# A change to a kernel

A Trainium2 kernel in Tile for eight cores. Each change is traced through the code before it is run; then its result is given, and at the end why.

## The inputs

From the reference program:

~~~python
kernel_name = 'mk_adaln_d1_jaxref_r4_9f0040'
_drawn_inputs = setup_float32
def setup_float32(seed: int=0):
    np.random.seed(seed)
    _w = jnp.asarray
    def _L0_attn_setup():
        import jax, jax.numpy as jnp
        import numpy as np
        D_INNER = 256
        STATE = 16
        DT_RANK = 64
        def _combine(carry, nxt):
            a1, b1 = carry
            a2, b2 = nxt
            return (a1 * a2, a2 * b1 + b2)
        key = jax.random.key(0)
        k_u, k_x, k_dt, k_b = jax.random.split(key, 4)
        u = jax.random.normal(k_u, (2, 512, D_INNER), dtype=jnp.float32)
        A_log = jnp.broadcast_to(jnp.log(jnp.arange(1, STATE + 1, dtype=jnp.float32))[None, :], (D_INNER, STATE))
        W_x = jax.random.normal(k_x, (DT_RANK + 2 * STATE, D_INNER), dtype=jnp.float32) * 0.02
        W_dt = jax.random.normal(k_dt, (D_INNER, DT_RANK), dtype=jnp.float32) * 0.02
        dt_init = jnp.exp(jax.random.uniform(k_b, (D_INNER,), dtype=jnp.float32) * (np.log(0.1) - np.log(0.001)) + np.log(0.001))
        b_dt = dt_init + jnp.log(-jnp.expm1(-dt_init))
        D_param = jnp.ones((D_INNER,), dtype=jnp.float32)
        return {'u': u, 'A_log': A_log, 'W_x': W_x, 'W_dt': W_dt, 'b_dt': b_dt, 'D_param': D_param}
    _L0_attn_in = _L0_attn_setup()
    def _L0_ffn_setup():
        import jax, jax.numpy as jnp
        import numpy as np
        TOP_K = 2
        key = jax.random.key(0)
        k1, k2, k3 = jax.random.split(key, 3)
        B, S, H, E = (4, 512, 256, 8)
        hidden_states = jax.random.normal(k1, (B, S, H), dtype=jnp.float32)
        Wg = jax.random.normal(k2, (H, E), dtype=jnp.float32) * H ** (-0.5)
        We = jax.random.normal(k3, (E, H, H), dtype=jnp.float32) * H ** (-0.5)
        be = jnp.zeros((E, H), dtype=jnp.float32)
        return {'hidden_states': hidden_states, 'Wg': Wg, 'We': We, 'be': be}
    _L0_ffn_in = _L0_ffn_setup()
    _L0_c = _w((lambda *s: np.random.randn(*s).astype(np.float32) * 0.05)(8, 256))
    _L0_wmod = _w((lambda *s: np.random.randn(*s).astype(np.float32) * 0.05)(256, 6 * 256) * 256 ** (-0.5))
    _d = {'L0_attn_u': _L0_attn_in['u'], 'L0_attn_A_log': _L0_attn_in['A_log'], 'L0_attn_W_x': _L0_attn_in['W_x'], 'L0_attn_W_dt': _L0_attn_in['W_dt'], 'L0_attn_b_dt': _L0_attn_in['b_dt'], 'L0_attn_D_param': _L0_attn_in['D_param'], 'L0_ffn_Wg': _L0_ffn_in['Wg'], 'L0_ffn_We': _L0_ffn_in['We'], 'L0_ffn_be': _L0_ffn_in['be'], 'L0_c': _L0_c, 'L0_wmod': _L0_wmod}
    _x0 = _d['L0_attn_u']
    _d['L0_attn_u'] = jax.random.normal(jax.random.fold_in(jax.random.key(0), 1), (8, 1024, 256), dtype=_x0.dtype)
    del _x0
    return _d
def setup_float32(seed=0):
    import zlib
    import numpy as np
    out = dict(_drawn_inputs(seed))
    spreads = {'L0_attn_D_param': (1.0, 0.2), 'L0_ffn_be': (0.0, 0.448)}
    factors = {'L0_attn_A_log': 8.0, 'L0_attn_W_x': 5.976, 'L0_attn_W_dt': 8.0, 'L0_attn_b_dt': 7.774}
    for name, (base, spread) in spreads.items():
        noise = np.random.default_rng([zlib.crc32(name.encode()), seed]).standard_normal(out[name].shape)
        drawn = base * np.exp(spread * noise) if base else spread * noise
        out[name] = jnp.asarray(drawn.astype(out[name].dtype))
    for name, factor in factors.items():
        out[name] = (out[name] * factor).astype(out[name].dtype)
    return out
def setup_inputs():
    return {k: jnp.asarray(v).astype(jnp.bfloat16) for k, v in setup_float32(0).items()}
~~~

## The kernel

This version passes the check below.

~~~python
import concourse.bass as bass
import concourse.tile as tile
from concourse import mybir
F32 = mybir.dt.float32
BF = mybir.dt.bfloat16
A = mybir.ActivationFunctionType
O = mybir.AluOpType
PSUM = bass.MemoryType.PSUM
L, D, N, E = 1024, 256, 16, 8
NB = L // 128
CH = 256
NCH = L // CH
def input_shard_spec():
    return {
        "L0_attn_u": (("core_a", "core_b", "hbm"), None, None),
        "L0_c": (("core_a", "core_b", "hbm"), None),
    }
def kernel(tc, ins, outs):
    nc = tc.nc
    out = outs[0]
    V, G, S, T = nc.vector, nc.gpsimd, nc.scalar, nc.tensor
    u_d = ins["L0_attn_u"]
    dbl_dram = nc.dram_tensor("dbl_scratch", [32, L], BF)
    with (
        tc.tile_pool(name="const", bufs=1) as cp,
        tc.tile_pool(name="work", bufs=2) as wp,
        tc.tile_pool(name="wk1", bufs=1) as w1,
        tc.tile_pool(name="small", bufs=4) as sp,
        tc.tile_pool(name="pmm", bufs=3, space=PSUM) as pmm,
        tc.tile_pool(name="pacc", bufs=2, space=PSUM) as pacc,
        tc.tile_pool(name="pex", bufs=3, space=PSUM) as pex,
    ):
        ccol = cp.tile([128, 2], BF, name="ccol")
        nc.sync.dma_start(ccol[:], ins["L0_c"][0, :].rearrange("(k p) -> p k", p=128))
        x = cp.tile([128, NB, D], BF, name="x")
        nc.sync.dma_start(x[:], u_d[0, :, :].rearrange("(c p) d -> p c d", p=128))
        wmod = cp.tile([128, 2, 6 * D], BF, name="wmod")
        nc.scalar.dma_start(wmod[:], ins["L0_wmod"][:, :].rearrange("(k p) m -> p k m", p=128))
        wx = cp.tile([96, D], BF, name="wx")
        nc.sync.dma_start(wx[:], ins["L0_attn_W_x"][:, :])
        wdt = cp.tile([128, 2, 64], BF, name="wdt")
        nc.sync.dma_start(wdt[:], ins["L0_attn_W_dt"][:, :].rearrange("(k p) r -> p k r", p=128))
        bdt = cp.tile([128, 2], BF, name="bdt")
        nc.sync.dma_start(bdt[:], ins["L0_attn_b_dt"][:].rearrange("(k p) -> p k", p=128))
        dpar = cp.tile([128, 2], BF, name="dpar")
        nc.sync.dma_start(dpar[:], ins["L0_attn_D_param"][:].rearrange("(k p) -> p k", p=128))
        alog = cp.tile([128, 2, N], BF, name="alog")
        nc.sync.dma_start(alog[:], ins["L0_attn_A_log"][:, :].rearrange("(k p) n -> p k n", p=128))
        wg = cp.tile([128, 2, E], BF, name="wg")
        nc.scalar.dma_start(wg[:], ins["L0_ffn_Wg"][:, :].rearrange("(k p) e -> p k e", p=128))
        we = cp.tile([128, 2, E, D], BF, name="we")
        for k in range(2):
            nc.scalar.dma_start(
                we[:, k], ins["L0_ffn_We"][:, k * 128:(k + 1) * 128, :].rearrange("e p m -> p e m"))
        be = cp.tile([1, E, D], BF, name="be")
        nc.scalar.dma_start(be[:], ins["L0_ffn_be"][:, :].rearrange("(o e) m -> o e m", o=1))
        ones = cp.tile([128, 128], BF, name="ones")
        G.memset(ones[:], 1.0)
        ident = cp.tile([128, 128], BF, name="ident")
        G.affine_select(ident[:], ones[:], pattern=[[-1, 128]], compare_op=O.is_equal, fill=0.0,
                        base=0, channel_multiplier=1)
        eps = cp.tile([128, 1], F32, name="eps")
        V.memset(eps[:], 1e-5)
        sig = cp.tile([128, 2], F32, name="sig")
        S.activation(sig[:], ccol[:], A.Exp, scale=-1.0)
        V.tensor_scalar(sig[:], sig[:], 1.0, None, op0=O.add)
        V.reciprocal(sig[:], sig[:])
        sil = cp.tile([128, 2], F32, name="sil")
        V.tensor_tensor(sil[:], sig[:], ccol[:], op=O.mult)
        shl = cp.tile([128, 2, 2], BF, name="shl")
        V.tensor_copy(shl[:, :, 0], sil[:])
        V.tensor_tensor(shl[:, :, 1], sil[:], shl[:, :, 0], op=O.subtract)
        pm = pmm.tile([128, 10, 2], F32, name="pm", tag="pmm")
        for j in range(10):
            for k in range(2):
                T.matmul(pm[:, j, :], lhsT=wmod[:, k, j * 128:(j + 1) * 128], rhs=shl[:, k, :],
                         start=(k == 0), stop=(k == 1))
        mod2 = cp.tile([128, 10, 2], F32, name="mod2")
        V.tensor_copy(mod2[:], pm[:])
        mod = cp.tile([128, 5, 2], F32, name="mod")
        V.tensor_tensor(mod[:].rearrange("p a b -> p (a b)"), mod2[:, :, 0], mod2[:, :, 1], op=O.add)
        sa, sb = mod[:, 0], mod[:, 3]
        ca1 = cp.tile([128, 2], F32, name="ca1")
        V.tensor_scalar(ca1[:], mod[:, 1], 1.0, None, op0=O.add)
        cb1 = cp.tile([128, 2], F32, name="cb1")
        V.tensor_scalar(cb1[:], mod[:, 4], 1.0, None, op0=O.add)
        def clamp(dst, src, shape, nm):
            sg = cp.tile(shape, F32, name="sg" + nm)
            V.tensor_scalar(sg[:], src, 0.0, 2.0, op0=O.is_ge, op1=O.mult)
            V.tensor_scalar(sg[:], sg[:], -1.0, None, op0=O.add)
            ab = cp.tile(shape, F32, name="ab" + nm)
            V.tensor_tensor(ab[:], sg[:], src, op=O.mult)
            V.tensor_scalar(ab[:], ab[:], 0.25, None, op0=O.max)
            V.tensor_tensor(dst, ab[:], sg[:], op=O.mult)
        ga = cp.tile([128, 2], F32, name="ga")
        clamp(ga[:], mod[:, 2], [128, 2], "a")
        gaD = cp.tile([128, 2], F32, name="gaD")
        V.tensor_tensor(gaD[:], ga[:], dpar[:], op=O.mult)
        srep = cp.tile([128, 2, 2, 128], BF, name="srep")
        for k in range(2):
            for i in range(2):
                V.tensor_scalar(srep[:, k, i, :], ones[:], shl[:, k, i:i + 1], None, op0=O.mult)
        pg = pmm.tile([128, D], F32, name="pg", tag="pmm")
        for q in range(4):
            T.matmul(pg[:], lhsT=srep[:, q // 2, q % 2, :], rhs=wmod[:, q // 2, 5 * D:6 * D],
                     start=(q == 0), stop=(q == 3))
        gbm = cp.tile([128, D], F32, name="gbm")
        V.tensor_copy(gbm[:], pg[:])
        gb = cp.tile([128, D], F32, name="gb")
        clamp(gb[:], gbm[:], [128, D], "b")
        dga = cp.tile([128, 2, 128], BF, name="dga")
        dgD = cp.tile([128, 2, 128], BF, name="dgD")
        for k in range(2):
            V.tensor_scalar(dga[:, k], ident[:], ga[:, k:k + 1], None, op0=O.mult)
            V.tensor_scalar(dgD[:, k], ident[:], gaD[:, k:k + 1], None, op0=O.mult)
        weg = cp.tile([128, 2, E, D], BF, name="weg")
        for k in range(2):
            G.tensor_tensor(weg[:, k], we[:, k], gb[:, None, :].to_broadcast([128, E, D]), op=O.mult)
        sbb = cp.tile([128, 2], BF, name="sbb")
        V.tensor_copy(sbb[:], sb)
        beg = cp.tile([1, E, D], BF, name="beg")
        G.tensor_tensor(beg[:], be[:], gb[0:1, None, :].to_broadcast([1, E, D]), op=O.mult)
        brow = cp.tile([1, E, D], BF, name="brow")
        for g in range(4):
            pb = pex.tile([128, 2, D], F32, name="pb", tag="pex")
            for k in range(2):
                T.matmul(pb[0:1], lhsT=sbb[:, k:k + 1], rhs=weg[:, k, 2 * g:2 * g + 2, :],
                         start=(k == 0), stop=False)
            T.matmul(pb[0:1], lhsT=ones[0:1, 0:1], rhs=beg[0:1, 2 * g:2 * g + 2, :], start=False, stop=True)
            S.activation(brow[0:1, 2 * g:2 * g + 2, :], pb[0:1], A.Copy)
        plb = pmm.tile([1, E], F32, name="plb", tag="pmm")
        for k in range(2):
            T.matmul(plb[:], lhsT=sbb[:, k:k + 1], rhs=wg[:, k, :], start=(k == 0), stop=(k == 1))
        lbrow = cp.tile([1, E], BF, name="lbrow")
        V.tensor_copy(lbrow[:], plb[:])
        wes = cp.tile([128, 2, E, D], BF, name="wes")
        wgs = cp.tile([128, 2, E], BF, name="wgs")
        for k in range(2):
            G.tensor_scalar(wes[:, k].rearrange("p e m -> p (e m)"), weg[:, k].rearrange("p e m -> p (e m)"),
                            cb1[:, k:k + 1], 1.0, op0=O.mult, op1=O.mult)
            G.tensor_scalar(wgs[:, k], wg[:, k], cb1[:, k:k + 1], 1.0, op0=O.mult, op1=O.mult)
        An = cp.tile([128, 2, N], F32, name="An")
        S.activation(An[:], alog[:], A.Exp)
        V.tensor_scalar(An[:], An[:], -1.0, None, op0=O.mult)
        bdtf = cp.tile([128, 2], F32, name="bdtf")
        V.tensor_copy(bdtf[:], bdt[:])
        wxT = cp.tile([128, 2, 96], BF, name="wxT")
        wdtT = cp.tile([64, 2, 128], BF, name="wdtT")
        for k in range(2):
            pt = pmm.tile([128, 128], BF, name="ptw", tag="pmm")
            T.transpose(pt[:, :96], wx[:, k * 128:(k + 1) * 128], ident[:96, :96])
            V.tensor_copy(wxT[:, k], pt[:, :96])
            pt2 = pmm.tile([128, 128], BF, name="ptw2", tag="pmm")
            T.transpose(pt2[:64, :], wdt[:, k], ident[:])
            V.tensor_copy(wdtT[:, k], pt2[:64, :])
        mv = cp.tile([128, NB, 2], F32, name="mv")
        for c in range(NB):
            st = sp.tile([128, 6], F32, name="st")
            V.bn_stats(st[:], x[:, c])
            V.bn_aggr(mv[:, c], st[:])
        rs = cp.tile([128, NB], F32, name="rs")
        S.activation(rs[:], mv[:, :, 1], A.Ln, bias=eps[:])
        S.activation(rs[:], rs[:], A.Exp, scale=-0.5)
        xh = cp.tile([128, NB, D], BF, name="xh")
        uT = cp.tile([128, 2, L], BF, name="uT")
        for c in range(NB):
            V.tensor_scalar(xh[:, c], x[:, c], mv[:, c, 0:1], rs[:, c:c + 1], op0=O.subtract, op1=O.mult)
        for k in range(2):
            for g in range(2):
                pt = pmm.tile([128, 512], BF, name="pxt", tag="pmm")
                for c in range(4):
                    T.transpose(pt[:, c * 128:(c + 1) * 128], xh[:, g * 4 + c, k * 128:(k + 1) * 128], ident[:])
                S.activation(uT[:, k, g * 512:(g + 1) * 512], pt[:], A.Identity, scale=ca1[:, k:k + 1],
                             bias=sa[:, k:k + 1])
        dblT = cp.tile([96, L], BF, name="dblT")
        dt = cp.tile([128, 2, L], F32, name="dt")
        dtu = cp.tile([128, 2, L], BF, name="dtu")
        for g in range(2):
            pd = pmm.tile([96, 512], F32, name="pd", tag="pmm")
            sl = slice(g * 512, (g + 1) * 512)
            for k in range(2):
                T.matmul(pd[:], lhsT=wxT[:, k], rhs=uT[:, k, sl], start=(k == 0), stop=(k == 1))
            V.tensor_copy(dblT[:, sl], pd[:])
            nc.sync.dma_start(dbl_dram[:, sl], dblT[64:96, sl])
        for g in range(2):
            sl = slice(g * 512, (g + 1) * 512)
            for k in range(2):
                pt = pmm.tile([128, 512], F32, name="pdt", tag="pmm")
                T.matmul(pt[:], lhsT=wdtT[:, k], rhs=dblT[0:64, sl], start=True, stop=True)
                S.activation(dt[:, k, sl], pt[:], A.Softplus, bias=bdtf[:, k:k + 1])
                V.tensor_tensor(dtu[:, k, sl], dt[:, k, sl], uT[:, k, sl], op=O.mult)
        osb = cp.tile([128, NB, D], BF, name="osb")
        hprev = [None, None]
        for j in range(NCH):
            tsl = slice(j * CH, (j + 1) * CH)
            brep = wp.tile([128, N, CH], BF, name="brep")
            crep = w1.tile([128, N, CH], BF, name="crep")
            nc.sync.dma_start(brep[:], dbl_dram[0:16, tsl].unsqueeze(0).to_broadcast([128, N, CH]))
            nc.sync.dma_start(crep[:], dbl_dram[16:32, tsl].unsqueeze(0).to_broadcast([128, N, CH]))
            chs = []
            for k in range(2):
                a = wp.tile([128, N, CH], F32, name="a", tag="a")
                for n in range(N):
                    S.activation(a[:, n], dt[:, k, tsl], A.Exp, scale=An[:, k, n:n + 1])
                b = wp.tile([128, N, CH], BF, name="b", tag="b")
                V.tensor_tensor(b[:], brep[:], dtu[:, k, None, tsl].to_broadcast([128, N, CH]), op=O.mult)
                h = wp.tile([128, N, CH], BF, name="h", tag=f"h{k}")
                ch = h
                for n in range(N):
                    init = 0.0 if j == 0 else hprev[k][:, n:n + 1]
                    V.tensor_tensor_scan(out=h[:, n], data0=a[:, n], data1=b[:, n], initial=init,
                                         op0=O.mult, op1=O.add)
                hl = sp.tile([128, N], F32, name="hl", tag=f"hl{k}")
                V.tensor_copy(hl[:], h[:, :, CH - 1])
                for q in range(4):
                    G.tensor_tensor(ch[:, q * 4:q * 4 + 4], h[:, q * 4:q * 4 + 4], crep[:, q * 4:q * 4 + 4], op=O.mult)
                hprev[k] = hl
                chs.append(ch)
            for s in range(CH // 128):
                c = j * (CH // 128) + s
                lsl = slice(c * 128, (c + 1) * 128)
                acc = pacc.tile([128, D], F32, name="acc", tag="acc")
                T.matmul(acc[:], lhsT=ident[:], rhs=x[:, c], start=True, stop=False, skip_group_check=True)
                for k in range(2):
                    ksl = slice(k * 128, (k + 1) * 128)
                    T.matmul(acc[:, ksl], lhsT=uT[:, k, lsl], rhs=dgD[:, k], start=False, stop=False,
                             skip_group_check=True)
                    for n in range(N):
                        T.matmul(acc[:, ksl], lhsT=chs[k][:, n, s * 128:(s + 1) * 128], rhs=dga[:, k],
                                 start=False, stop=(n == N - 1), skip_group_check=True)
                st = sp.tile([128, 6], F32, name="st2")
                V.bn_stats(st[:], acc[:])
                mv2 = sp.tile([128, 2], F32, name="mv2")
                V.bn_aggr(mv2[:], st[:])
                r2 = sp.tile([128, 1], F32, name="r2")
                S.activation(r2[:], mv2[:, 1:2], A.Ln, bias=eps[:])
                S.activation(r2[:], r2[:], A.Exp, scale=-0.5)
                nm = sp.tile([128, 1], F32, name="nm")
                V.tensor_scalar(nm[:], mv2[:, 0:1], r2[:], -1.0, op0=O.mult, op1=O.mult)
                xh2 = wp.tile([128, D], BF, name="xh2")
                S.activation(xh2[:], acc[:], A.Identity, scale=r2[:], bias=nm[:])
                pt = pmm.tile([128, 2, 128], BF, name="pt2", tag="pmm")
                for k in range(2):
                    T.transpose(pt[:, k], xh2[:, k * 128:(k + 1) * 128], ident[:])
                xT = wp.tile([128, 2, 128], BF, name="xT")
                V.tensor_copy(xT[:], pt[:])
                pl = pmm.tile([128, E], F32, name="pl", tag="pmm")
                for k in range(2):
                    T.matmul(pl[:], lhsT=xT[:, k], rhs=wgs[:, k], start=(k == 0), stop=False)
                T.matmul(pl[:], lhsT=ones[0:1, :], rhs=lbrow[:], start=False, stop=True)
                top = sp.tile([128, 8], F32, name="top")
                lg = sp.tile([128, 8], F32, name="lg")
                V.tensor_copy(lg[:], pl[:])
                V.max(top[:], lg[:])
                el = sp.tile([128, 8], F32, name="el")
                V.tensor_scalar(el[:], lg[:], top[:, 0:1], None, op0=O.subtract)
                S.activation(el[:], el[:], A.Exp)
                gm = sp.tile([128, 8], F32, name="gm")
                gs = sp.tile([128, 1], F32, name="gs")
                V.scalar_tensor_tensor(gm[:], lg[:], top[:, 1:2], el[:], op0=O.is_ge, op1=O.mult, accum_out=gs[:])
                V.reciprocal(gs[:], gs[:])
                V.tensor_scalar(gm[:], gm[:], gs[:], None, op0=O.mult)
                ge = wp.tile([128, E, D], BF, name="ge")
                for g in range(4):
                    px = pex.tile([128, 2, D], F32, name="px", tag="pex")
                    T.matmul(px[:], lhsT=ones[0:1, :], rhs=brow[0:1, 2 * g:2 * g + 2, :], start=True, stop=False)
                    for k in range(2):
                        T.matmul(px[:], lhsT=xT[:, k], rhs=wes[:, k, 2 * g:2 * g + 2, :], start=False, stop=(k == 1))
                    for i in range(2):
                        e = 2 * g + i
                        S.activation(ge[:, e], px[:, i], A.Copy, scale=gm[:, e:e + 1])
                for e in range(E):
                    T.matmul(acc[:], lhsT=ident[:], rhs=ge[:, e], start=False, stop=(e == E - 1),
                             skip_group_check=True)
                V.tensor_copy(osb[:, c], acc[:])
        src = nc.dram_tensor("gsrc", [L * D], BF)
        dst = nc.dram_tensor("gdst", [8 * L * D], BF)
        nc.sync.dma_start(src[:].rearrange("(c p d) -> p c d", p=128, d=D), osb[:])
        with tc.collective(replica_groups=[list(range(8))], shared_outs=[dst[:]], sems=1) as cc:
            (recv,) = cc.sems
            inc = cc.remote_dma_broadcast_einops(dst[:], src[:], remote_sem=recv, repeat="R c -> S (R c)")
            cc.wait_inc(recv, inc, acquire=[dst[:]])
        for r in range(8):
            eng = nc.sync if r % 2 == 0 else nc.scalar
            eng.dma_start(out[r, :, :].rearrange("(a l) d -> a (l d)", a=16),
                          dst[r * L * D:(r + 1) * L * D].rearrange("(a f) -> a f", a=16))
~~~

## The check

Each version is built for the chip and then run in the instruction-level simulator with its race detector on. The run must end, and the outputs must be finite and agree with the reference within bounds. A version can fail by a data race, a semaphore race, a deadlock, NaN or inf, wrong values, a read of memory that it has not written, or a refusal by the build. The simulator fills memory that was never written with NaN and refuses most reads of bytes that still belong to an earlier tile. Tile gives a tile its slot at its first write; tiles of one tag take their slots in the order in which the code first writes them, while other ready work may be reordered; a deadlock over slots is found when the kernel is built.

## Change 1, to the kernel above

~~~diff
--- before.py
+++ after.py
@@ -8,8 +8,9 @@
 PSUM = bass.MemoryType.PSUM
 L, D, N, E = 1024, 256, 16, 8
 NB = L // 128
-CH = 256
-NCH = L // CH
+CHUNKS = [(0, 128), (128, 256), (384, 256), (640, 256), (896, 128)]
+GROUPS = [(0, 2), (2, 6), (6, 8)]
+MAXCH = 256
 def input_shard_spec():
     return {
         "L0_attn_u": (("core_a", "core_b", "hbm"), None, None),
@@ -20,49 +21,62 @@
     out = outs[0]
     V, G, S, T = nc.vector, nc.gpsimd, nc.scalar, nc.tensor
     u_d = ins["L0_attn_u"]
-    dbl_dram = nc.dram_tensor("dbl_scratch", [32, L], BF)
+    c_dram = nc.dram_tensor("c_scratch", [16, L], BF)
+    dst = [nc.dram_tensor(f"gdst{c}", [8 * 128, D], BF) for c in range(NB)]
     with (
         tc.tile_pool(name="const", bufs=1) as cp,
+        tc.tile_pool(name="apool", bufs=8) as ap_,
+        tc.tile_pool(name="hpool", bufs=2) as hp,
+        tc.tile_pool(name="chpool", bufs=6) as chp,
         tc.tile_pool(name="work", bufs=2) as wp,
-        tc.tile_pool(name="wk1", bufs=1) as w1,
         tc.tile_pool(name="small", bufs=4) as sp,
-        tc.tile_pool(name="pmm", bufs=3, space=PSUM) as pmm,
+        tc.tile_pool(name="pmm", bufs=1, space=PSUM) as pmm,
+        tc.tile_pool(name="pb", bufs=3, space=PSUM) as pbp,
         tc.tile_pool(name="pacc", bufs=2, space=PSUM) as pacc,
-        tc.tile_pool(name="pex", bufs=3, space=PSUM) as pex,
+        tc.tile_pool(name="pxg", bufs=1, space=PSUM) as pxg,
     ):
         ccol = cp.tile([128, 2], BF, name="ccol")
         nc.sync.dma_start(ccol[:], ins["L0_c"][0, :].rearrange("(k p) -> p k", p=128))
         x = cp.tile([128, NB, D], BF, name="x")
-        nc.sync.dma_start(x[:], u_d[0, :, :].rearrange("(c p) d -> p c d", p=128))
+        xv = u_d[0, :, :].rearrange("(c p) d -> p c d", p=128)
         wmod = cp.tile([128, 2, 6 * D], BF, name="wmod")
-        nc.scalar.dma_start(wmod[:], ins["L0_wmod"][:, :].rearrange("(k p) m -> p k m", p=128))
+        wmv = ins["L0_wmod"][:, :].rearrange("(k p) m -> p k m", p=128)
+        nc.sync.dma_start(x[:, 0:2], xv[:, 0:2])
+        nc.gpsimd.dma_start(wmod[:, :, 0:512], wmv[:, :, 0:512])
+        nc.sync.dma_start(x[:, 2:NB], xv[:, 2:NB])
         wx = cp.tile([96, D], BF, name="wx")
-        nc.sync.dma_start(wx[:], ins["L0_attn_W_x"][:, :])
+        nc.gpsimd.dma_start(wx[:], ins["L0_attn_W_x"][:, :])
         wdt = cp.tile([128, 2, 64], BF, name="wdt")
         nc.sync.dma_start(wdt[:], ins["L0_attn_W_dt"][:, :].rearrange("(k p) r -> p k r", p=128))
         bdt = cp.tile([128, 2], BF, name="bdt")
         nc.sync.dma_start(bdt[:], ins["L0_attn_b_dt"][:].rearrange("(k p) -> p k", p=128))
+        alog = cp.tile([128, 2, N], BF, name="alog")
+        nc.sync.dma_start(alog[:], ins["L0_attn_A_log"][:, :].rearrange("(k p) n -> p k n", p=128))
         dpar = cp.tile([128, 2], BF, name="dpar")
         nc.sync.dma_start(dpar[:], ins["L0_attn_D_param"][:].rearrange("(k p) -> p k", p=128))
-        alog = cp.tile([128, 2, N], BF, name="alog")
-        nc.sync.dma_start(alog[:], ins["L0_attn_A_log"][:, :].rearrange("(k p) n -> p k n", p=128))
+        nc.sync.dma_start(wmod[:, :, 512:1536], wmv[:, :, 512:1536])
         wg = cp.tile([128, 2, E], BF, name="wg")
-        nc.scalar.dma_start(wg[:], ins["L0_ffn_Wg"][:, :].rearrange("(k p) e -> p k e", p=128))
+        nc.sync.dma_start(wg[:], ins["L0_ffn_Wg"][:, :].rearrange("(k p) e -> p k e", p=128))
         we = cp.tile([128, 2, E, D], BF, name="we")
         for k in range(2):
-            nc.scalar.dma_start(
+            nc.sync.dma_start(
                 we[:, k], ins["L0_ffn_We"][:, k * 128:(k + 1) * 128, :].rearrange("e p m -> p e m"))
-        be = cp.tile([1, E, D], BF, name="be")
-        nc.scalar.dma_start(be[:], ins["L0_ffn_be"][:, :].rearrange("(o e) m -> o e m", o=1))
+        be = cp.tile([E, D], BF, name="be")
+        nc.sync.dma_start(be[:], ins["L0_ffn_be"][:, :])
         ones = cp.tile([128, 128], BF, name="ones")
-        G.memset(ones[:], 1.0)
+        V.memset(ones[:], 1.0)
         ident = cp.tile([128, 128], BF, name="ident")
         G.affine_select(ident[:], ones[:], pattern=[[-1, 128]], compare_op=O.is_equal, fill=0.0,
                         base=0, channel_multiplier=1)
-        eps = cp.tile([128, 1], F32, name="eps")
-        V.memset(eps[:], 1e-5)
+        mhalf = cp.tile([128, NB], F32, name="mhalf")
+        V.memset(mhalf[:], -0.5)
+        mask32 = cp.tile([128, 32], BF, name="mask32")
+        with nc.allow_low_precision(reason="0/1 mask"):
+            V.tensor_reduce(mask32[:], ident[:].rearrange("p (q j) -> p j q", q=4),
+                            axis=mybir.AxisListType.X, op=O.add)
         sig = cp.tile([128, 2], F32, name="sig")
-        S.activation(sig[:], ccol[:], A.Exp, scale=-1.0)
+        V.tensor_scalar(sig[:], ccol[:], -80.0, None, op0=O.max)
+        S.activation(sig[:], sig[:], A.Exp, scale=-1.0)
         V.tensor_scalar(sig[:], sig[:], 1.0, None, op0=O.add)
         V.reciprocal(sig[:], sig[:])
         sil = cp.tile([128, 2], F32, name="sil")
@@ -70,217 +84,257 @@
         shl = cp.tile([128, 2, 2], BF, name="shl")
         V.tensor_copy(shl[:, :, 0], sil[:])
         V.tensor_tensor(shl[:, :, 1], sil[:], shl[:, :, 0], op=O.subtract)
-        pm = pmm.tile([128, 10, 2], F32, name="pm", tag="pmm")
-        for j in range(10):
-            for k in range(2):
-                T.matmul(pm[:, j, :], lhsT=wmod[:, k, j * 128:(j + 1) * 128], rhs=shl[:, k, :],
-                         start=(k == 0), stop=(k == 1))
-        mod2 = cp.tile([128, 10, 2], F32, name="mod2")
-        V.tensor_copy(mod2[:], pm[:])
         mod = cp.tile([128, 5, 2], F32, name="mod")
-        V.tensor_tensor(mod[:].rearrange("p a b -> p (a b)"), mod2[:, :, 0], mod2[:, :, 1], op=O.add)
+        for (j0, j1) in ((0, 4), (4, 10)):
+            pm = pmm.tile([128, 10, 2], F32, name="pm", tag="pmm")
+            for j in range(j0, j1):
+                for k in range(2):
+                    T.matmul(pm[:, j, :], lhsT=wmod[:, k, j * 128:(j + 1) * 128], rhs=shl[:, k, :],
+                             start=(k == 0), stop=(k == 1))
+            V.tensor_reduce(mod[:].rearrange("p a b -> p (a b)")[:, j0:j1], pm[:, j0:j1],
+                            axis=mybir.AxisListType.X, op=O.add)
+            if j0 == 0:
+                ca1 = cp.tile([128, 2], F32, name="ca1")
+                V.tensor_scalar(ca1[:], mod[:, 1], 1.0, None, op0=O.add)
         sa, sb = mod[:, 0], mod[:, 3]
-        ca1 = cp.tile([128, 2], F32, name="ca1")
-        V.tensor_scalar(ca1[:], mod[:, 1], 1.0, None, op0=O.add)
         cb1 = cp.tile([128, 2], F32, name="cb1")
         V.tensor_scalar(cb1[:], mod[:, 4], 1.0, None, op0=O.add)
-        def clamp(dst, src, shape, nm):
+        An = cp.tile([128, 2, N], F32, name="An")
+        S.activation(An[:], alog[:], A.Exp)
+        G.tensor_scalar(An[:], An[:], -1.0, 1.0, op0=O.mult, op1=O.mult)
+        bdtf = cp.tile([128, 2], F32, name="bdtf")
+        G.tensor_copy(bdtf[:], bdt[:])
+        wxT = cp.tile([128, 2, 96], BF, name="wxT")
+        wdtT = cp.tile([64, 2, 128], BF, name="wdtT")
+        pt = pmm.tile([128, 2, 128], BF, name="ptw", tag="pmm")
+        for k in range(2):
+            T.transpose(pt[:, k, :96], wx[:, k * 128:(k + 1) * 128], ident[:96, :96])
+        V.tensor_copy(wxT[:, :], pt[:, :, :96])
+        pt2 = pbp.tile([128, 2, 128], BF, name="ptw2", tag="pb")
+        for k in range(2):
+            T.transpose(pt2[:64, k, :], wdt[:, k], ident[:])
+        V.tensor_copy(wdtT[:], pt2[:64])
+        mv = cp.tile([128, NB, 2], F32, name="mv")
+        vpe = cp.tile([128, NB], F32, name="vpe")
+        rs = cp.tile([128, NB], F32, name="rs")
+        nm1 = cp.tile([128, NB], F32, name="nm1")
+        xh = cp.tile([128, NB, D], BF, name="xh")
+        uT = cp.tile([128, 2, L], BF, name="uT")
+        dtrT = cp.tile([96, L], BF, name="dtrT")
+        dt = cp.tile([128, 2, L], F32, name="dt")
+        dtu = cp.tile([128, 2, L], BF, name="dtu")
+        dtuT = cp.tile([128, NB, D], BF, name="dtuT")
+        btok = cp.tile([128, NB, N], BF, name="btok")
+        bdg = cp.tile([128, NB, N, 32], BF, name="bdg")
+        for (c0, c1) in GROUPS:
+            for c in range(c0, c1):
+                st = sp.tile([128, 6], F32, name="st")
+                V.bn_stats(st[:], x[:, c])
+                V.bn_aggr(mv[:, c], st[:])
+            V.tensor_scalar(vpe[:, c0:c1], mv[:, c0:c1, 1], 1e-5, None, op0=O.add)
+            G.tensor_tensor(rs[:, c0:c1], vpe[:, c0:c1], mhalf[:, c0:c1], op=O.pow)
+            for c in range(c0, c1):
+                V.tensor_scalar(xh[:, c], x[:, c], mv[:, c, 0:1], rs[:, c:c + 1], op0=O.subtract, op1=O.mult)
+        def front(c0, c1):
+            w = (c1 - c0) * 128
+            sl = slice(c0 * 128, c1 * 128)
+            for k in range(2):
+                pt = pbp.tile([128, 512], BF, name="pxt", tag="pb")
+                for c in range(c0, c1):
+                    T.transpose(pt[:, (c - c0) * 128:(c - c0 + 1) * 128], xh[:, c, k * 128:(k + 1) * 128], ident[:])
+                S.activation(uT[:, k, sl], pt[:, :w], A.Identity, scale=ca1[:, k:k + 1], bias=sa[:, k:k + 1])
+            pd = pmm.tile([96, 512], F32, name="pd", tag="pmm")
+            for k in range(2):
+                T.matmul(pd[:, :w], lhsT=wxT[:, k], rhs=uT[:, k, sl], start=(k == 0), stop=(k == 1))
+            S.activation(dtrT[:, sl], pd[:, :w], A.Copy)
+            nc.sync.dma_start(c_dram[:, sl], dtrT[80:96, sl])
+            pbt = pbp.tile([128, 8, N], F32, name="pbt", tag="pb")
+            for c in range(c0, c1):
+                for k in range(2):
+                    T.matmul(pbt[:, c - c0], lhsT=uT[:, k, c * 128:(c + 1) * 128], rhs=wxT[:, k, 64:80],
+                             start=(k == 0), stop=(k == 1))
+            V.tensor_copy(btok[:, c0:c1], pbt[:, :c1 - c0])
+            for k in range(2):
+                pt = pbp.tile([128, 512], F32, name="pdt", tag="pb")
+                T.matmul(pt[:, :w], lhsT=wdtT[:, k], rhs=dtrT[0:64, sl], start=True, stop=True)
+                S.activation(dt[:, k, sl], pt[:, :w], A.Softplus, bias=bdtf[:, k:k + 1])
+                V.tensor_tensor(dtu[:, k, sl], dt[:, k, sl], uT[:, k, sl], op=O.mult)
+            for c in range(c0, c1):
+                pt = pmm.tile([128, 2, 128], BF, name="pdu", tag="pmm")
+                for k in range(2):
+                    T.transpose(pt[:, k], dtu[:, k, c * 128:(c + 1) * 128], ident[:])
+                V.tensor_copy(dtuT[:, c], pt[:].rearrange("p k d -> p (k d)"))
+                G.tensor_tensor(bdg[:, c], mask32[:, None, :].to_broadcast([128, N, 32]),
+                                btok[:, c, :, None].to_broadcast([128, N, 32]), op=O.mult)
+        for g in GROUPS:
+            front(*g)
+        def clamp(dst, src, shape, nm, eng):
             sg = cp.tile(shape, F32, name="sg" + nm)
-            V.tensor_scalar(sg[:], src, 0.0, 2.0, op0=O.is_ge, op1=O.mult)
-            V.tensor_scalar(sg[:], sg[:], -1.0, None, op0=O.add)
+            eng.tensor_scalar(sg[:], src, 0.0, 2.0, op0=O.is_ge, op1=O.mult)
+            eng.tensor_scalar(sg[:], sg[:], -1.0, 0.0, op0=O.add, op1=O.add)
             ab = cp.tile(shape, F32, name="ab" + nm)
-            V.tensor_tensor(ab[:], sg[:], src, op=O.mult)
-            V.tensor_scalar(ab[:], ab[:], 0.25, None, op0=O.max)
-            V.tensor_tensor(dst, ab[:], sg[:], op=O.mult)
+            eng.tensor_tensor(ab[:], sg[:], src, op=O.mult)
+            eng.tensor_scalar(ab[:], ab[:], 0.25, 1.0, op0=O.max, op1=O.mult)
+            eng.tensor_tensor(dst, ab[:], sg[:], op=O.mult)
         ga = cp.tile([128, 2], F32, name="ga")
-        clamp(ga[:], mod[:, 2], [128, 2], "a")
+        clamp(ga[:], mod[:, 2], [128, 2], "a", G)
         gaD = cp.tile([128, 2], F32, name="gaD")
-        V.tensor_tensor(gaD[:], ga[:], dpar[:], op=O.mult)
+        G.tensor_tensor(gaD[:], ga[:], dpar[:], op=O.mult)
         srep = cp.tile([128, 2, 2, 128], BF, name="srep")
         for k in range(2):
             for i in range(2):
-                V.tensor_scalar(srep[:, k, i, :], ones[:], shl[:, k, i:i + 1], None, op0=O.mult)
+                G.tensor_scalar(srep[:, k, i, :], ones[:], shl[:, k, i:i + 1], 1.0, op0=O.mult, op1=O.mult)
         pg = pmm.tile([128, D], F32, name="pg", tag="pmm")
         for q in range(4):
             T.matmul(pg[:], lhsT=srep[:, q // 2, q % 2, :], rhs=wmod[:, q // 2, 5 * D:6 * D],
                      start=(q == 0), stop=(q == 3))
         gbm = cp.tile([128, D], F32, name="gbm")
-        V.tensor_copy(gbm[:], pg[:])
+        S.activation(gbm[:], pg[:], A.Copy)
         gb = cp.tile([128, D], F32, name="gb")
-        clamp(gb[:], gbm[:], [128, D], "b")
+        clamp(gb[:], gbm[:], [128, D], "b", G)
         dga = cp.tile([128, 2, 128], BF, name="dga")
         dgD = cp.tile([128, 2, 128], BF, name="dgD")
         for k in range(2):
-            V.tensor_scalar(dga[:, k], ident[:], ga[:, k:k + 1], None, op0=O.mult)
-            V.tensor_scalar(dgD[:, k], ident[:], gaD[:, k:k + 1], None, op0=O.mult)
-        weg = cp.tile([128, 2, E, D], BF, name="weg")
-        for k in range(2):
-            G.tensor_tensor(weg[:, k], we[:, k], gb[:, None, :].to_broadcast([128, E, D]), op=O.mult)
-        sbb = cp.tile([128, 2], BF, name="sbb")
-        V.tensor_copy(sbb[:], sb)
-        beg = cp.tile([1, E, D], BF, name="beg")
-        G.tensor_tensor(beg[:], be[:], gb[0:1, None, :].to_broadcast([1, E, D]), op=O.mult)
-        brow = cp.tile([1, E, D], BF, name="brow")
-        for g in range(4):
-            pb = pex.tile([128, 2, D], F32, name="pb", tag="pex")
-            for k in range(2):
-                T.matmul(pb[0:1], lhsT=sbb[:, k:k + 1], rhs=weg[:, k, 2 * g:2 * g + 2, :],
-                         start=(k == 0), stop=False)
-            T.matmul(pb[0:1], lhsT=ones[0:1, 0:1], rhs=beg[0:1, 2 * g:2 * g + 2, :], start=False, stop=True)
-            S.activation(brow[0:1, 2 * g:2 * g + 2, :], pb[0:1], A.Copy)
+            G.tensor_scalar(dga[:, k], ident[:], ga[:, k:k + 1], 1.0, op0=O.mult, op1=O.mult)
+            G.tensor_scalar(dgD[:, k], ident[:], gaD[:, k:k + 1], 1.0, op0=O.mult, op1=O.mult)
+        for k in range(2):
+            for i in range(4):
+                G.tensor_tensor(we[:, k, 2 * i:2 * i + 2], we[:, k, 2 * i:2 * i + 2],
+                                gb[:, None, :].to_broadcast([128, 2, D]), op=O.mult)
+        sbz = cp.tile([128, 2, E, E], BF, name="sbz")
+        G.memset(sbz[:], 0.0)
+        for e in range(E):
+            G.tensor_copy(sbz[:, :, e, e], sb)
+        beg = cp.tile([E, D], BF, name="beg")
+        G.tensor_tensor(beg[:], be[:], gb[0:E, :], op=O.mult)
+        pb8 = pmm.tile([E, D], F32, name="pb8", tag="pmm")
+        T.matmul(pb8[:], lhsT=ident[0:E, 0:E], rhs=beg[:], start=True, stop=False)
+        for e in range(E):
+            for k in range(2):
+                T.matmul(pb8[:], lhsT=sbz[:, k, e], rhs=we[:, k, e, :], start=False, stop=(e == E - 1 and k == 1))
+        bes = cp.tile([E, D], BF, name="bes")
+        S.activation(bes[:], pb8[:], A.Copy)
         plb = pmm.tile([1, E], F32, name="plb", tag="pmm")
         for k in range(2):
-            T.matmul(plb[:], lhsT=sbb[:, k:k + 1], rhs=wg[:, k, :], start=(k == 0), stop=(k == 1))
+            T.matmul(plb[:], lhsT=sbz[:, k, 0, 0:1], rhs=wg[:, k, :], start=(k == 0), stop=(k == 1))
         lbrow = cp.tile([1, E], BF, name="lbrow")
-        V.tensor_copy(lbrow[:], plb[:])
+        S.activation(lbrow[:], plb[:], A.Copy)
         wes = cp.tile([128, 2, E, D], BF, name="wes")
         wgs = cp.tile([128, 2, E], BF, name="wgs")
         for k in range(2):
-            G.tensor_scalar(wes[:, k].rearrange("p e m -> p (e m)"), weg[:, k].rearrange("p e m -> p (e m)"),
-                            cb1[:, k:k + 1], 1.0, op0=O.mult, op1=O.mult)
             G.tensor_scalar(wgs[:, k], wg[:, k], cb1[:, k:k + 1], 1.0, op0=O.mult, op1=O.mult)
-        An = cp.tile([128, 2, N], F32, name="An")
-        S.activation(An[:], alog[:], A.Exp)
-        V.tensor_scalar(An[:], An[:], -1.0, None, op0=O.mult)
-        bdtf = cp.tile([128, 2], F32, name="bdtf")
-        V.tensor_copy(bdtf[:], bdt[:])
-        wxT = cp.tile([128, 2, 96], BF, name="wxT")
-        wdtT = cp.tile([64, 2, 128], BF, name="wdtT")
-        for k in range(2):
-            pt = pmm.tile([128, 128], BF, name="ptw", tag="pmm")
-            T.transpose(pt[:, :96], wx[:, k * 128:(k + 1) * 128], ident[:96, :96])
-            V.tensor_copy(wxT[:, k], pt[:, :96])
-            pt2 = pmm.tile([128, 128], BF, name="ptw2", tag="pmm")
-            T.transpose(pt2[:64, :], wdt[:, k], ident[:])
-            V.tensor_copy(wdtT[:, k], pt2[:64, :])
-        mv = cp.tile([128, NB, 2], F32, name="mv")
-        for c in range(NB):
-            st = sp.tile([128, 6], F32, name="st")
-            V.bn_stats(st[:], x[:, c])
-            V.bn_aggr(mv[:, c], st[:])
-        rs = cp.tile([128, NB], F32, name="rs")
-        S.activation(rs[:], mv[:, :, 1], A.Ln, bias=eps[:])
-        S.activation(rs[:], rs[:], A.Exp, scale=-0.5)
-        xh = cp.tile([128, NB, D], BF, name="xh")
-        uT = cp.tile([128, 2, L], BF, name="uT")
-        for c in range(NB):
-            V.tensor_scalar(xh[:, c], x[:, c], mv[:, c, 0:1], rs[:, c:c + 1], op0=O.subtract, op1=O.mult)
-        for k in range(2):
-            for g in range(2):
-                pt = pmm.tile([128, 512], BF, name="pxt", tag="pmm")
-                for c in range(4):
-                    T.transpose(pt[:, c * 128:(c + 1) * 128], xh[:, g * 4 + c, k * 128:(k + 1) * 128], ident[:])
-                S.activation(uT[:, k, g * 512:(g + 1) * 512], pt[:], A.Identity, scale=ca1[:, k:k + 1],
-                             bias=sa[:, k:k + 1])
-        dblT = cp.tile([96, L], BF, name="dblT")
-        dt = cp.tile([128, 2, L], F32, name="dt")
-        dtu = cp.tile([128, 2, L], BF, name="dtu")
-        for g in range(2):
-            pd = pmm.tile([96, 512], F32, name="pd", tag="pmm")
-            sl = slice(g * 512, (g + 1) * 512)
-            for k in range(2):
-                T.matmul(pd[:], lhsT=wxT[:, k], rhs=uT[:, k, sl], start=(k == 0), stop=(k == 1))
-            V.tensor_copy(dblT[:, sl], pd[:])
-            nc.sync.dma_start(dbl_dram[:, sl], dblT[64:96, sl])
-        for g in range(2):
-            sl = slice(g * 512, (g + 1) * 512)
-            for k in range(2):
-                pt = pmm.tile([128, 512], F32, name="pdt", tag="pmm")
-                T.matmul(pt[:], lhsT=wdtT[:, k], rhs=dblT[0:64, sl], start=True, stop=True)
-                S.activation(dt[:, k, sl], pt[:], A.Softplus, bias=bdtf[:, k:k + 1])
-                V.tensor_tensor(dtu[:, k, sl], dt[:, k, sl], uT[:, k, sl], op=O.mult)
+            for i in range(2):
+                G.tensor_scalar(wes[:, k, 4 * i:4 * i + 4], we[:, k, 4 * i:4 * i + 4],
+                                cb1[:, k:k + 1], 1.0, op0=O.mult, op1=O.mult)
         osb = cp.tile([128, NB, D], BF, name="osb")
         hprev = [None, None]
-        for j in range(NCH):
-            tsl = slice(j * CH, (j + 1) * CH)
-            brep = wp.tile([128, N, CH], BF, name="brep")
-            crep = w1.tile([128, N, CH], BF, name="crep")
-            nc.sync.dma_start(brep[:], dbl_dram[0:16, tsl].unsqueeze(0).to_broadcast([128, N, CH]))
-            nc.sync.dma_start(crep[:], dbl_dram[16:32, tsl].unsqueeze(0).to_broadcast([128, N, CH]))
-            chs = []
-            for k in range(2):
-                a = wp.tile([128, N, CH], F32, name="a", tag="a")
-                for n in range(N):
-                    S.activation(a[:, n], dt[:, k, tsl], A.Exp, scale=An[:, k, n:n + 1])
-                b = wp.tile([128, N, CH], BF, name="b", tag="b")
-                V.tensor_tensor(b[:], brep[:], dtu[:, k, None, tsl].to_broadcast([128, N, CH]), op=O.mult)
-                h = wp.tile([128, N, CH], BF, name="h", tag=f"h{k}")
-                ch = h
-                for n in range(N):
-                    init = 0.0 if j == 0 else hprev[k][:, n:n + 1]
-                    V.tensor_tensor_scan(out=h[:, n], data0=a[:, n], data1=b[:, n], initial=init,
-                                         op0=O.mult, op1=O.add)
-                hl = sp.tile([128, N], F32, name="hl", tag=f"hl{k}")
-                V.tensor_copy(hl[:], h[:, :, CH - 1])
-                for q in range(4):
-                    G.tensor_tensor(ch[:, q * 4:q * 4 + 4], h[:, q * 4:q * 4 + 4], crep[:, q * 4:q * 4 + 4], op=O.mult)
-                hprev[k] = hl
-                chs.append(ch)
-            for s in range(CH // 128):
-                c = j * (CH // 128) + s
-                lsl = slice(c * 128, (c + 1) * 128)
+        def ffn(c, acc):
+            st = sp.tile([128, 6], F32, name="st2")
+            V.bn_stats(st[:], acc[:])
+            mv2 = sp.tile([128, 2], F32, name="mv2")
+            V.bn_aggr(mv2[:], st[:])
+            v2 = sp.tile([128, 1], F32, name="v2")
+            G.tensor_scalar(v2[:], mv2[:, 1:2], 1e-5, 1.0, op0=O.add, op1=O.mult)
+            r2 = sp.tile([128, 1], F32, name="r2")
+            G.tensor_tensor(r2[:], v2[:], mhalf[:, 0:1], op=O.pow)
+            nm = sp.tile([128, 1], F32, name="nm")
+            G.tensor_scalar(nm[:], mv2[:, 0:1], r2[:], -1.0, op0=O.mult, op1=O.mult)
+            xh2 = wp.tile([128, D], BF, name="xh2")
+            S.activation(xh2[:], acc[:], A.Identity, scale=r2[:], bias=nm[:])
+            pt = pmm.tile([128, 2, 128], BF, name="pt2", tag="pmm")
+            for k in range(2):
+                T.transpose(pt[:, k], xh2[:, k * 128:(k + 1) * 128], ident[:])
+            xT = wp.tile([128, 2, 128], BF, name="xT")
+            S.activation(xT[:], pt[:], A.Copy)
+            pl = pmm.tile([128, E], F32, name="pl", tag="pmm")
+            for k in range(2):
+                T.matmul(pl[:], lhsT=xT[:, k], rhs=wgs[:, k], start=(k == 0), stop=False)
+            T.matmul(pl[:], lhsT=ones[0:1, :], rhs=lbrow[:], start=False, stop=True)
+            lg = sp.tile([128, 8], F32, name="lg")
+            V.tensor_copy(lg[:], pl[:])
+            top = sp.tile([128, 8], F32, name="top")
+            V.max(top[:], lg[:])
+            el = sp.tile([128, 8], F32, name="el")
+            V.tensor_scalar(el[:], lg[:], top[:, 0:1], None, op0=O.subtract)
+            S.activation(el[:], el[:], A.Exp)
+            gm = sp.tile([128, 8], F32, name="gm")
+            gs = sp.tile([128, 1], F32, name="gs")
+            V.scalar_tensor_tensor(gm[:], lg[:], top[:, 1:2], el[:], op0=O.is_ge, op1=O.mult, accum_out=gs[:])
+            V.reciprocal(gs[:], gs[:])
+            gmb = sp.tile([128, 8], BF, name="gmb")
+            V.tensor_scalar(gmb[:], gm[:], gs[:], None, op0=O.mult)
+            gd = wp.tile([128, E, 32], BF, name="gd")
+            G.tensor_tensor(gd[:], mask32[:, None, :].to_broadcast([128, E, 32]),
+                            gmb[:, :, None].to_broadcast([128, E, 32]), op=O.mult)
+            pgt = pmm.tile([E, 128], BF, name="pgt", tag="pmm")
+            T.transpose(pgt[:], gmb[:], ident[:])
+            gT = wp.tile([E, 128], BF, name="gT")
+            S.activation(gT[:], pgt[:], A.Copy)
+            T.matmul(acc[:], lhsT=gT[:], rhs=bes[:], start=False, stop=False, skip_group_check=True)
+            xg = wp.tile([128, 2, E, 128], BF, name="xg")
+            for k in range(2):
+                px = pxg.tile([128, 4, E, 32], F32, name="px", tag="pxg")
+                for q in (0, 2, 1, 3):
+                    ps = slice(32 * q, 32 * q + 32)
+                    T.matmul(px[:, q], lhsT=xh2[ps, k * 128:(k + 1) * 128], rhs=gd[ps], start=True, stop=True,
+                             skip_group_check=True)
+                S.activation(xg[:, k].rearrange("p e (q j) -> p q e j", q=4), px[:], A.Copy)
+            for k in range(2):
+                for e in range(E):
+                    T.matmul(acc[:], lhsT=xg[:, k, e, :], rhs=wes[:, k, e, :], start=False,
+                             stop=(k == 1 and e == E - 1), skip_group_check=True)
+            S.activation(osb[:, c], acc[:], A.Copy)
+            with tc.collective(replica_groups=[list(range(8))], shared_outs=[dst[c][:, :]], sems=1) as cc:
+                (recv,) = cc.sems
+                inc = cc.remote_dma_broadcast_einops(dst[c][:, :], osb[:, c], remote_sem=recv,
+                                                     repeat="R p f -> S (R p) f")
+                cc.wait_inc(recv, inc, acquire=[dst[c][:, :]])
+            nc.sync.dma_start(out[:, c * 128:(c + 1) * 128, :],
+                              dst[c][:, :].rearrange("(r p) d -> r p d", r=8))
+        for (t0, ch) in CHUNKS:
+            tsl = slice(t0, t0 + ch)
+            crep_ = wp.tile([128, N * MAXCH], BF, name="crep")
+            crep = crep_[:, :N * ch].rearrange("p (n l) -> p n l", n=N)
+            nc.sync.dma_start(crep, c_dram[:, tsl].unsqueeze(0).to_broadcast([128, N, ch]))
+            accs = []
+            for s in range(ch // 128):
                 acc = pacc.tile([128, D], F32, name="acc", tag="acc")
-                T.matmul(acc[:], lhsT=ident[:], rhs=x[:, c], start=True, stop=False, skip_group_check=True)
+                accs.append(acc)
+                T.matmul(acc[:], lhsT=ident[:], rhs=x[:, t0 // 128 + s], start=True, stop=False, skip_group_check=True)
                 for k in range(2):
-                    ksl = slice(k * 128, (k + 1) * 128)
-                    T.matmul(acc[:, ksl], lhsT=uT[:, k, lsl], rhs=dgD[:, k], start=False, stop=False,
-                             skip_group_check=True)
-                    for n in range(N):
-                        T.matmul(acc[:, ksl], lhsT=chs[k][:, n, s * 128:(s + 1) * 128], rhs=dga[:, k],
-                                 start=False, stop=(n == N - 1), skip_group_check=True)
-                st = sp.tile([128, 6], F32, name="st2")
-                V.bn_stats(st[:], acc[:])
-                mv2 = sp.tile([128, 2], F32, name="mv2")
-                V.bn_aggr(mv2[:], st[:])
-                r2 = sp.tile([128, 1], F32, name="r2")
-                S.activation(r2[:], mv2[:, 1:2], A.Ln, bias=eps[:])
-                S.activation(r2[:], r2[:], A.Exp, scale=-0.5)
-                nm = sp.tile([128, 1], F32, name="nm")
-                V.tensor_scalar(nm[:], mv2[:, 0:1], r2[:], -1.0, op0=O.mult, op1=O.mult)
-                xh2 = wp.tile([128, D], BF, name="xh2")
-                S.activation(xh2[:], acc[:], A.Identity, scale=r2[:], bias=nm[:])
-                pt = pmm.tile([128, 2, 128], BF, name="pt2", tag="pmm")
-                for k in range(2):
-                    T.transpose(pt[:, k], xh2[:, k * 128:(k + 1) * 128], ident[:])
-                xT = wp.tile([128, 2, 128], BF, name="xT")
-                V.tensor_copy(xT[:], pt[:])
-                pl = pmm.tile([128, E], F32, name="pl", tag="pmm")
-                for k in range(2):
-                    T.matmul(pl[:], lhsT=xT[:, k], rhs=wgs[:, k], start=(k == 0), stop=False)
-                T.matmul(pl[:], lhsT=ones[0:1, :], rhs=lbrow[:], start=False, stop=True)
-                top = sp.tile([128, 8], F32, name="top")
-                lg = sp.tile([128, 8], F32, name="lg")
-                V.tensor_copy(lg[:], pl[:])
-                V.max(top[:], lg[:])
-                el = sp.tile([128, 8], F32, name="el")
-                V.tensor_scalar(el[:], lg[:], top[:, 0:1], None, op0=O.subtract)
-                S.activation(el[:], el[:], A.Exp)
-                gm = sp.tile([128, 8], F32, name="gm")
-                gs = sp.tile([128, 1], F32, name="gs")
-                V.scalar_tensor_tensor(gm[:], lg[:], top[:, 1:2], el[:], op0=O.is_ge, op1=O.mult, accum_out=gs[:])
-                V.reciprocal(gs[:], gs[:])
-                V.tensor_scalar(gm[:], gm[:], gs[:], None, op0=O.mult)
-                ge = wp.tile([128, E, D], BF, name="ge")
+                    T.matmul(acc[:, k * 128:(k + 1) * 128], lhsT=uT[:, k, t0 + s * 128:t0 + (s + 1) * 128],
+                             rhs=dgD[:, k], start=False, stop=False, skip_group_check=True)
+            npb = 512 // ch
+            for k in range(2):
+                h_ = hp.tile([128, N * MAXCH], BF, name="h", tag=f"h{k}")
+                h = h_[:, :N * ch].rearrange("p (n l) -> p n l", n=N)
                 for g in range(4):
-                    px = pex.tile([128, 2, D], F32, name="px", tag="pex")
-                    T.matmul(px[:], lhsT=ones[0:1, :], rhs=brow[0:1, 2 * g:2 * g + 2, :], start=True, stop=False)
-                    for k in range(2):
-                        T.matmul(px[:], lhsT=xT[:, k], rhs=wes[:, k, 2 * g:2 * g + 2, :], start=False, stop=(k == 1))
-                    for i in range(2):
-                        e = 2 * g + i
-                        S.activation(ge[:, e], px[:, i], A.Copy, scale=gm[:, e:e + 1])
-                for e in range(E):
-                    T.matmul(acc[:], lhsT=ident[:], rhs=ge[:, e], start=False, stop=(e == E - 1),
-                             skip_group_check=True)
-                V.tensor_copy(osb[:, c], acc[:])
-        src = nc.dram_tensor("gsrc", [L * D], BF)
-        dst = nc.dram_tensor("gdst", [8 * L * D], BF)
-        nc.sync.dma_start(src[:].rearrange("(c p d) -> p c d", p=128, d=D), osb[:])
-        with tc.collective(replica_groups=[list(range(8))], shared_outs=[dst[:]], sems=1) as cc:
-            (recv,) = cc.sems
-            inc = cc.remote_dma_broadcast_einops(dst[:], src[:], remote_sem=recv, repeat="R c -> S (R c)")
-            cc.wait_inc(recv, inc, acquire=[dst[:]])
-        for r in range(8):
-            eng = nc.sync if r % 2 == 0 else nc.scalar
-            eng.dma_start(out[r, :, :].rearrange("(a l) d -> a (l d)", a=16),
-                          dst[r * L * D:(r + 1) * L * D].rearrange("(a f) -> a f", a=16))
+                    a_ = ap_.tile([128, 4 * MAXCH], F32, name="a", tag="a")
+                    a = a_[:, :4 * ch].rearrange("p (n l) -> p n l", n=4)
+                    for i in range(4):
+                        S.activation(a[:, i], dt[:, k, tsl], A.Exp, scale=An[:, k, 4 * g + i:4 * g + i + 1])
+                    for b in range(4 // npb):
+                        pb = pbp.tile([128, npb, ch], F32, name="pb", tag="pb")
+                        n0 = 4 * g + b * npb
+                        for s in range(ch // 128):
+                            c = t0 // 128 + s
+                            for q in range(4):
+                                ps = slice(32 * q, 32 * q + 32)
+                                T.matmul(pb[:, :, s * 128 + 32 * q:s * 128 + 32 * q + 32],
+                                         lhsT=dtuT[ps, c, k * 128:(k + 1) * 128], rhs=bdg[ps, c, n0:n0 + npb, :],
+                                         start=True, stop=True, skip_group_check=True)
+                        for i in range(npb):
+                            n = n0 + i
+                            init = 0.0 if hprev[k] is None else hprev[k][:, n, -1:]
+                            V.tensor_tensor_scan(out=h[:, n], data0=a[:, b * npb + i], data1=pb[:, i], initial=init,
+                                                 op0=O.mult, op1=O.add)
+                    cht_ = chp.tile([128, 4 * MAXCH], BF, name="cht", tag="cht")
+                    cht = cht_[:, :4 * ch].rearrange("p (n l) -> p n l", n=4)
+                    G.tensor_tensor(cht, h[:, 4 * g:4 * g + 4], crep[:, 4 * g:4 * g + 4], op=O.mult)
+                    for s in range(ch // 128):
+                        for i in range(4):
+                            T.matmul(accs[s][:, k * 128:(k + 1) * 128], lhsT=cht[:, i, s * 128:(s + 1) * 128],
+                                     rhs=dga[:, k], start=False, stop=(g == 3 and i == 3), skip_group_check=True)
+                hprev[k] = h
+            for s in range(ch // 128):
+                ffn(t0 // 128 + s, accs[s])
~~~

### Trace

1. Hunks in order.
 - Constants: `CHUNKS` 128/256/256/256/128 and `GROUPS` (0,2),(2,6),(6,8).
 - DRAM: `c_dram` [16, L], eight `gdst{c}`.
 - Pools: `apool` 8, `hpool` 2, `chpool` 6; PSUM `pmm` 1, `pb` 3, `pacc` 2, `pxg` 1.
 - Loads split over SP and Pool; `be` becomes [E, D].
 - `mhalf`, `mask32`; `pm` in two halves; weight transposes move up.
 - `front()` builds `uT`, `dtrT`, `btok`, `dt`, `dtu`, `dtuT`, `bdg`.
 - Constant work moves to GpSimd; `sbz`, `bes` replace `brow`.
 - `ffn()` uses `gd`, `px`, `xg` and one collective per block.
 - The scan reads `b` from PSUM tile `pb`, filled by K=32 matmuls; the carry is read from the old `h`.

2. PSUM space. `px` is 4·8·32·4 = 4096 bytes, two banks; `pb` is npb·ch·4 = 2048 bytes, one bank. The total is 1+3+2+2 = 8 banks, which fits. SBUF: the large constants come to about 75 KB, `apool` 32768, `hpool` 2·2·8192 = 32768, `chpool` 12288, `work` 2·14080 = 28160. About 181 KB plus small tiles lies well under 208 KiB.

3. Slots. With one `pmm` slot, does a tile wait for a later one? Each is written, evacuated, then replaced: `pt2` by `xT`, `pl` by `lg`, `pgt` by `gT`, `pb8` by `bes`. `pacc` has two slots and a chunk holds at most two accumulators; `ffn` for both precedes the next chunk's first `acc` write. `h` has two slots per k: chunk j reads j-1, and j+1 takes the slot of j-1 after its last carry read. No cycle appears.

4. `pm`. The first trip writes j 0..3 and reduces `pm[:, 0:4]`; the second writes 4..9 and reads those only. `ca1` needs j 2 and 3, both ready. The k=0 start and k=1 accumulate of one j are adjacent, so a later start in the bank hurts no open group. Nothing unwritten is read.

5. `front(0,2)`: w=256, `xh` 0..1 are ready. `dtrT` rows 64:80 are B and 80:96 are C; `c_dram` receives only C, and `btok` gets B from `wxT[:, k, 64:80]`. `front(2,6)` has w=512, `front(6,8)` w=256. Chunk (128,256) crosses groups, but every `front` is issued before the chunk loop and writes its whole range. `c_dram` and `crep` meet in DRAM through tracked tensors.

6. Values of `b`. `mask32[p,j]` sums `ident` over q, so it is 1 where p mod 32 = j. `bdg[p,c,n,j]` is that mask times B. The contraction over partitions 32q..32q+31 leaves `dtu[d,t]*B[t,n]` at column 32q+j. For ch=128, npb=4 and there is one trip of `b`; for ch=256, npb=2 and two trips, with `a[:, b * npb + i]` covering 0..3. The algebra holds.

7. Who holds the four q matmuls apart in `pb`? The lines are `ps = slice(32 * q, 32 * q + 32)` and `lhsT=dtuT[ps, c, ...]`, output `pb[:, :, s*128+32*q:...]`. The operands start at partitions 0, 32, 64, 96, so these are four row tiles. Their outputs cover all 128 partitions and the same 2048-byte bank, at disjoint columns. The Trainium skill's page on TensorE states that matmuls in different row groups run concurrently, starting about 4 ns apart. In-order completion therefore does not separate their writes.

8. Do disjoint columns help? The Trainium skill's PSUM page says different row tiles may not access one PSUM bank at the same time, and that software must synchronise them. It reports error 1004 at four or more fp32 columns per matmul. Here each writes npb·32 = 128 (ch=128) or 64 (ch=256) columns. Tile serialises two different engines on a bank, but two TensorE instructions get queue order only, which does not suffice across row tiles. The first trip (t0=0, k=0, g=0) already issues q=0..3 back to back with no wait; the middle trip t0=384 issues eight per tile, and the last, t0=896, four again.

9. Could a slot wait or a semaphore fall between them? All four write one tile, whose slot is taken at q=0. Their inputs `dtuT[:, c]` and `bdg[:, c]` are complete per block before q=0. No line orders q=1 after q=0 lands. The suspicion stands: a PSUM bank conflict between row tiles.

10. `px` tries an order: `for q in (0, 2, 1, 3)`. Each q takes 8·32·4 = 1024 bytes, so q 0,1 lie in the first bank and 2,3 in the second. Neighbours alternate banks, yet q=1 may start about 8 ns after q=0, whose 256 columns need over 100 ns. Same fault, softened but not removed.

11. `ffn` algebra. `xg` is the transposed `xh2` scaled by each gate; times `wes` it sums the experts. `gT` times `bes` adds the gated biases; `sbz[:, k, e]` has only column e filled after the memset. These agree with the earlier form. Mid-group reads of `acc` by `bn_stats` remain tracked across engines.

12. Operands. The scan takes one PSUM tensor (`pb[:, i]`) and one SBUF tensor, within the single-PSUM-input limit. A bf16 `[P,1]` initial value may be read at its own dtype; the carry rounding is small beside the existing bf16 `h`. GpSimd touches only SBUF: `mod`, `gbm`, `btok` and `mv2` are SBUF copies. The Trainium skill does not say whether GpSimd takes `pow`.

13. Collectives. Each block has its own `gdst{c}` and `recv`; `osb[:, c]` is written once, and the out DMA follows `acquire`. The internals of the collective are not printed.

14. Forecast. The only fault the lines support is the row-tile conflict, met first in `pb` at the first chunk and again in `px`. What tempers it is whether the race detector models concurrent row tiles; without that, the arithmetic and slots would let the version through. A PSUM data race is the leading expectation.

Verdict before the run: it fails with a data race (chance of passing: 45 in 100).

### Result

The version failed with a data race.

~~~text
concourse.bass_interp.WorkerRaceCondition: Worker process crashed during simulation: 1 (exit code 1), 2 (exit code 1), 3 (exit code 1), 4 (exit code 1), 5 (exit code 1), 6 (exit code 1), 7 (exit code 1), 8 (exit code 1)
Worker 1 raised bass_rust.PsumBankConflict: PSUM bank conflict (core 0): PE WRITE(pb_492) and the earlier PE WRITE(pb_492) both use PSUM bank 3, partitions 0-31, and nothing orders them: the earlier instruction is PE instruction #174 and engine PE is only synchronized with PE instructions through #168. PSUM collision: two Tensor Engine matmuls from different row tiles (stationary operands at SBUF partitions 0 and 32, tiling mode 32x128) write the same PSUM bank quadrant (partitions 0-127 and 0-127) without ordering. The PE array runs different row tiles of one tiling mode concurrently; on trn2 [cut]
Prior Instruction I-493 :  PE Matmult wait:S[Pool_88]>=32 out=[dt.float32@pb_492_set:[[512, 128], [128, 4], [1, 32]]] in=[dt.bfloat16@bdg_222_set:[[4096, 32], [1, 128]], dt.bfloat16@dtuT_220_set:[[2048, 32], [1, 128]]] start_tensor_calc=True stop_tensor_calc=True tile_size=(32, 128) tile_position=(0, 0) ldweights=False  layer=timed_kernel
Current Instruction I-494 :  PE Matmult out=[dt.float32@pb_492_set+32:[[512, 128], [128, 4], [1, 32]]] in=[dt.bfloat16@bdg_222_set+131072:[[4096, 32], [1, 128]], dt.bfloat16@dtuT_220_set+65536:[[2048, 32], [1, 128]]] start_tensor_calc=True stop_tensor_calc=True tile_size=(32, 128) tile_position=(32, 0) ldweights=False  layer=timed_kernel
Prior Instruction Traceback:
File "kernel.py", line 323, in kernel
T.matmul(pb[:, :, s * 128 + 32 * q:s * 128 + 32 * q + 32],
~~~

## Trying a fix

Steps 7 to 9 found it, and step 10 its twin in `px`. I-493 and I-494 are q=0 and q=1 of `pb_492`: row tiles 0 and 32, columns 0 and +32, bank 3; PE is synchronised only through #168, before #174. Each block needs one K=128 row tile.

~~~diff
--- before.py
+++ after.py
@@ -71,8 +71,4 @@
         mhalf = cp.tile([128, NB], F32, name="mhalf")
         V.memset(mhalf[:], -0.5)
-        mask32 = cp.tile([128, 32], BF, name="mask32")
-        with nc.allow_low_precision(reason="0/1 mask"):
-            V.tensor_reduce(mask32[:], ident[:].rearrange("p (q j) -> p j q", q=4),
-                            axis=mybir.AxisListType.X, op=O.add)
         sig = cp.tile([128, 2], F32, name="sig")
         V.tensor_scalar(sig[:], ccol[:], -80.0, None, op0=O.max)
@@ -126,5 +122,4 @@
         dtuT = cp.tile([128, NB, D], BF, name="dtuT")
         btok = cp.tile([128, NB, N], BF, name="btok")
-        bdg = cp.tile([128, NB, N, 32], BF, name="bdg")
         for (c0, c1) in GROUPS:
             for c in range(c0, c1):
@@ -165,6 +160,4 @@
                     T.transpose(pt[:, k], dtu[:, k, c * 128:(c + 1) * 128], ident[:])
                 V.tensor_copy(dtuT[:, c], pt[:].rearrange("p k d -> p (k d)"))
-                G.tensor_tensor(bdg[:, c], mask32[:, None, :].to_broadcast([128, N, 32]),
-                                btok[:, c, :, None].to_broadcast([128, N, 32]), op=O.mult)
         for g in GROUPS:
             front(*g)
@@ -264,7 +257,7 @@
             gmb = sp.tile([128, 8], BF, name="gmb")
             V.tensor_scalar(gmb[:], gm[:], gs[:], None, op0=O.mult)
-            gd = wp.tile([128, E, 32], BF, name="gd")
-            G.tensor_tensor(gd[:], mask32[:, None, :].to_broadcast([128, E, 32]),
-                            gmb[:, :, None].to_broadcast([128, E, 32]), op=O.mult)
+            gd = wp.tile([128, E, 128], BF, name="gd")
+            G.tensor_tensor(gd[:], ident[:, None, :].to_broadcast([128, E, 128]),
+                            gmb[:, :, None].to_broadcast([128, E, 128]), op=O.mult)
             pgt = pmm.tile([E, 128], BF, name="pgt", tag="pmm")
             T.transpose(pgt[:], gmb[:], ident[:])
@@ -274,10 +267,9 @@
             xg = wp.tile([128, 2, E, 128], BF, name="xg")
             for k in range(2):
-                px = pxg.tile([128, 4, E, 32], F32, name="px", tag="pxg")
-                for q in (0, 2, 1, 3):
-                    ps = slice(32 * q, 32 * q + 32)
-                    T.matmul(px[:, q], lhsT=xh2[ps, k * 128:(k + 1) * 128], rhs=gd[ps], start=True, stop=True,
-                             skip_group_check=True)
-                S.activation(xg[:, k].rearrange("p e (q j) -> p q e j", q=4), px[:], A.Copy)
+                px = pxg.tile([128, E, 128], F32, name="px", tag="pxg")
+                for i in range(2):
+                    T.matmul(px[:, 4 * i:4 * i + 4], lhsT=xh2[:, k * 128:(k + 1) * 128],
+                             rhs=gd[:, 4 * i:4 * i + 4], start=True, stop=True, skip_group_check=True)
+                S.activation(xg[:, k], px[:], A.Copy)
             for k in range(2):
                 for e in range(E):
@@ -298,5 +290,10 @@
             nc.sync.dma_start(crep, c_dram[:, tsl].unsqueeze(0).to_broadcast([128, N, ch]))
             accs = []
+            bds = []
             for s in range(ch // 128):
+                bd = sp.tile([128, N, 128], BF, name="bd", tag="bd")
+                G.tensor_tensor(bd[:], ident[:, None, :].to_broadcast([128, N, 128]),
+                                btok[:, t0 // 128 + s, :, None].to_broadcast([128, N, 128]), op=O.mult)
+                bds.append(bd)
                 acc = pacc.tile([128, D], F32, name="acc", tag="acc")
                 accs.append(acc)
@@ -319,9 +316,7 @@
                         for s in range(ch // 128):
                             c = t0 // 128 + s
-                            for q in range(4):
-                                ps = slice(32 * q, 32 * q + 32)
-                                T.matmul(pb[:, :, s * 128 + 32 * q:s * 128 + 32 * q + 32],
-                                         lhsT=dtuT[ps, c, k * 128:(k + 1) * 128], rhs=bdg[ps, c, n0:n0 + npb, :],
-                                         start=True, stop=True, skip_group_check=True)
+                            T.matmul(pb[:, :, s * 128:(s + 1) * 128],
+                                     lhsT=dtuT[:, c, k * 128:(k + 1) * 128], rhs=bds[s][:, n0:n0 + npb, :],
+                                     start=True, stop=True, skip_group_check=True)
                         for i in range(npb):
                             n = n0 + i
~~~

Both sites now contract all 128 partitions against a diagonal operand, so no two row tiles share a bank, and the added products are zero. `bd` takes 4·4096 bytes in place of 8192, and `gd` grows by 3072 over two slots: about 192 KB with the rest, below 208 KiB. Two chunks of `bd` fit four slots, so no slot cycle is expected. A later fault in the per-block collectives or the values may still have been hidden. Chance of passing: 80 in 100.

The patched version passed the check.

The pass confirms that both sites, `pb` and `px`, are clean with one K=128 matmul per block or per half of the experts; neither hunk was tested alone, and the patched version was not run on a chip. The patch cures the fault: no 32-row tiles remain there. It gives up the 32-row split, `mask32`, and the building of all eight blocks of `bdg` in `front`; `bd` now comes per chunk from four slots.

## Why change 1 failed

The rule is on the Trainium skill's PSUM page: row tiles of one tiling mode run concurrently and may not write one bank quadrant unordered. Disjoint columns do not help, and Tile adds only queue order between two TensorE instructions.

Before the change, `b` was a VectorE product in SBUF with no matmul, and the matmuls into `px` all had operands starting at partition 0, so no second row tile existed.

The fault is real on the chip: the skill page measured error 1004 from such writes at four or more fp32 columns (this kernel itself not run there).

The trace in hindsight. Steps 7 to 9 decided it and hold. Step 14's doubt, "whether the race detector models concurrent row tiles", is settled: it does. Step 10's second fault in `px` was not reached by the failing run; the patched version lacks it, since two K=128 matmuls now write `px`, one per bank. Step 12's open point, `pow` on GpSimd, and step 13's collectives are unchanged in the patched version, which passed with both.

To carry over. When a change splits a contraction into slices of fewer than 128 partitions, so that its matmuls use different row tiles of one tiling mode, check whether the slices' matmuls write one PSUM bank quadrant with nothing ordering them; disjoint columns and TensorE queue order do not protect different row tiles of one tiling mode.
